# A change to a kernel

A Trainium2 kernel in Tile. Each change is traced through the code before it is run; then its result is given, and at the end why.

## The inputs

From the reference program:

~~~python
kernel_name = 'mk_conv_seq_d2_conv_nchw128_9ff37a'
~~~

The reference program's inputs, by name, type and shape:

~~~text
x: float32 [16, 128, 56, 56]
L0_conv_pos_w: float32 [128, 1, 3, 3]
L0_conv_pos_b: float32 [128]
L0_conv_ln1_g: float32 [128]
L0_conv_ln1_b: float32 [128]
L0_conv_qkv_w: float32 [128, 384]
L0_conv_qkv_b: float32 [384]
L0_conv_lepe_w: float32 [128, 1, 5, 5]
L0_conv_lepe_b: float32 [128]
L0_conv_wo_w: float32 [128, 128]
L0_conv_wo_b: float32 [128]
L0_conv_ln2_g: float32 [128]
L0_conv_ln2_b: float32 [128]
L0_conv_mlp_w1: float32 [128, 384]
L0_conv_mlp_b1: float32 [384]
L0_conv_mlp_w2: float32 [384, 128]
L0_conv_mlp_b2: float32 [128]
L1_conv_conv_w: float32 [128, 128, 3, 3]
L1_conv_conv_b: float32 [128]
L1_conv_gn_w: float32 [128]
L1_conv_gn_b: float32 [128]
L1_conv_in_proj_w: float32 [64, 16]
L1_conv_conv1d_w: float32 [32, 1, 4]
L1_conv_conv1d_b: float32 [32]
L1_conv_x_proj_w: float32 [33, 32]
L1_conv_dt_proj_w: float32 [32, 1]
L1_conv_dt_proj_b: float32 [32]
L1_conv_A_log: float32 [32, 16]
L1_conv_D: float32 [32]
L1_conv_out_proj_w: float32 [16, 32]
~~~

## The kernel

This version passes the check below. Parts that the changes do not touch are left out, as marked.

~~~python
from contextlib import ExitStack
from functools import partial
import numpy as np
import concourse.bass as bass
import concourse.tile as tile
from concourse import mybir
from concourse._compat import with_exitstack
F32 = mybir.dt.float32
U32 = mybir.dt.uint32
AF = mybir.ActivationFunctionType
ALU = mybir.AluOpType
AX = mybir.AxisListType
PSUM = bass.MemoryType.PSUM
P = 128
H = W = 56
HW = H * W
WIN = 7
NW = WIN * WIN
WP = 64
BLK = 448
NBLK = HW // BLK
HEADS = 4
HD = 32
TOPK = 4
HID = 384
SCALE = P ** -0.5
LN_EPS = 1e-6
GN_EPS = 1e-5
EXP_LN = "natural_log_exp_and_others"
SILU = "silu_and_others"
_PERM = np.concatenate([np.arange(0, P, 2), np.arange(1, P, 2)])
def _vectors(cols):
    return np.ascontiguousarray(np.stack(cols, axis=1))
# ... lines 34 to 47 left out
def _layer0_constants():
    mean = np.full((P, P), 1.0 / P, np.float32)
    return {"k_ident": np.eye(P, dtype=np.float32), "k_mean": mean, "k_centre": np.eye(P, dtype=np.float32) - mean}
_J, _L4, _D8 = np.arange(P) // 32, np.arange(P) // 8 % 4, np.arange(P) % 8
_D = 8 * _J + _D8
def _layer1_arrays(w):
# ... lines 54 to 68 left out
    xp = w["x_proj_w"]
    same = _L4[:, None] == _L4[None, :]
    wv = np.where(same, xp[0][_D][:, None], np.float32(0))
    wbc = np.zeros((P, 2, 4, 16), np.float32)
    alog = np.zeros((P, 4, 16, 8), np.float32)
# ... lines 74 to 94 left out
def _layer1_constants():
    group = _PERM // 32
    gmask = (group[:, None] == group[None, :]).astype(np.float32) / 32.0
    amask = np.zeros((P, 4, 16, 8), np.float32)
    sel = np.zeros((16, 8, 4, 4, 8), np.float32)
# ... lines 100 to 114 left out
def _load(nc, pool, ap, name):
    t = pool.tile(list(ap.shape), F32, tag=name, name=name)
    nc.sync.dma_start(t, ap)
    return t
def _act_set(tc, name):
    tc.keep_in_program_order(tc.nc.scalar.preload_act_table_set(name))
def _chain(tc, start):
    last = {}
    for i in tc.nc.cur_bb.bb.instructions[start:]:
        before = last.get(i.engine)
        if before is not None:
            tc.add_manual_dep(
                i, before, mybir.DependencyInfo(mybir.DependencyClass.NoSync, mybir.DependencyReason.DATA),
                reason="program order",
            )
        last[i.engine] = i.name
class Convolution:
    def __init__(self, nc, pool, t, x1):
        self.nc, self.t, self.x1, self.tails = nc, t, x1, {}
        self.pad = pool.tile([P, H + 2, W + 2], F32, tag="pad", name="pad")
        self.second = pool.tile([P, H + 2, W + 2], F32, tag="y", name="y")
        self.y = self.second.rearrange("c h w -> c (h w)")
        self.weights = pool.tile([P, 9, P], F32, tag="conv", name="conv")
        self.vec = pool.tile(list(t["b_vec"].shape), F32, tag="vec1", name="vec1")
        self.tails[0] = pool.tile([P, 64], F32, tag="tail0", name="tail_0")
    def bring(self):
        self.nc.sync.dma_start(self.weights, self.t["b_conv"])
        self.nc.sync.dma_start(self.vec, self.t["b_vec"])
    def load(self, b):
        self.nc.sync.dma_start(self.pad[:, 1 : H + 1, 1 : W + 1], self.x1[b].rearrange("c (h w) -> c h w", w=W))
    def taps(self, bank, i, taps):
        for k in taps:
            dy, dx = divmod(k, 3)
            self.nc.tensor.matmul(
                bank[:, 0:BLK], lhsT=self.weights[:, k, :],
                rhs=self.pad[:, 8 * i + dy : 8 * i + dy + 8, dx : dx + W], start=(k == 0), stop=(k == 8),
            )
    def keep(self, bank, b, i):
        y, tail, at, bias = self.y, self.tails[b], i * BLK, self.vec[:, 0:1]
        def put(dst, rows, src):
            self.nc.scalar.activation(dst[rows], bank[rows, src], AF.Identity, bias=bias[rows])
        lo, hi = slice(0, 64), slice(64, P)
        if i == NBLK - 1:
            put(y[:, at : HW - 64], lo, slice(0, BLK - 64))
            put(tail, lo, slice(BLK - 64, BLK))
        else:
            put(y[:, at : at + BLK], lo, slice(0, BLK))
        if i == 0:
            put(tail, hi, slice(0, 64))
            put(y[:, 0 : BLK - 64], hi, slice(64, BLK))
        else:
            put(y[:, at - 64 : at + BLK - 64], hi, slice(0, BLK))
@with_exitstack
def layer0(ctx: ExitStack, tc: tile.TileContext, x, t, x1, conv):
    nc = tc.nc
    NB = x.shape[0]
    AHEAD = 5
    OPS = [("begin", 0)] + [(kind, k) for k in range(1, 8) for kind in ("product", "sum")]
    xv = x.rearrange("b (c two) h w -> b two c h w", two=2)
    cst = ctx.enter_context(tc.tile_pool(name="l0c", bufs=1))
    w1 = ctx.enter_context(tc.tile_pool(name="l0w1", bufs=1))
    w2 = ctx.enter_context(tc.tile_pool(name="l0w2", bufs=2))
    w3 = ctx.enter_context(tc.tile_pool(name="l0w3", bufs=3))
    w6 = ctx.enter_context(tc.tile_pool(name="l0w6", bufs=AHEAD + 1))
    banks = ctx.enter_context(tc.tile_pool(name="l0p", bufs=1, space=PSUM))
    pads = (conv.pad, conv.second)
    for pad in pads:
        for edge in (pad[:, 0, :], pad[:, H + 1, :], pad[:, :, 0], pad[:, :, W + 1]):
            nc.gpsimd.memset(edge, 0.0)
    pos = _load(nc, cst, t["a_pos"], "pos")
    ident = _load(nc, cst, t["k_ident"], "ident0")
    for rows in (slice(0, 27), slice(27, H)):
        for two in range(2):
            nc.sync.dma_start(
                pads[0][64 * two : 64 * two + 64, 1 + rows.start : 1 + rows.stop, 1 : W + 1], xv[0, two][:, rows]
            )
    lep = _load(nc, cst, t["a_lepe"], "lep")
    vec = _load(nc, cst, t["a_vec"], "vec0")
    mean = _load(nc, cst, t["k_mean"], "mean")
    centre = _load(nc, cst, t["k_centre"], "centre")
    wqkv = _load(nc, cst, t["a_qkv"], "wqkv")
    wm1 = _load(nc, cst, t["a_w1"], "wm1")
    wo = _load(nc, cst, t["a_wo"], "wo0")
    wm2 = _load(nc, cst, t["a_w2"], "wm2")
    pos_b, ln1_g, ln1_b, lepe_b, wo_b, ln2_g, ln2_b, mlp_b2 = (vec[:, i : i + 1] for i in range(8))
    def bank(name):
        return banks.tile([P, 512], F32, tag=name, name=name)
    g0, ptt, pvt, po, *sums_ = (bank(k) for k in ("g0", "ptt", "pvt", "po", "lepe0", "lepe1"))
    ps = banks.tile([P, 2, 512], F32, tag="ps", name="ps")
    nc.vector.tensor_scalar_add(pos[:, 4:5], pos[:, 4:5], 1.0)
    diag = conv.weights
    for k in range(9):
        nc.vector.tensor_scalar_mul(diag[:, k, :], ident, pos[:, k : k + 1])
    eps = cst.tile([P, 1], F32, tag="eps0", name="eps0")
    nc.vector.memset(eps, LN_EPS)
    zero = cst.tile([P, 1], F32, tag="zero0", name="zero0")
    nc.vector.memset(zero, 0.0)
    vpads = [cst.tile([P, 12, W + 4], F32, tag=f"vpad{k}", name=f"vpad{k}") for k in range(3)]
    for v in vpads:
        nc.gpsimd.memset(v, 0.0)
    images = [{"b": b, "xh": {}, "y2": {}, "q": {}} for b in range(NB)]
    held = {}
    def load(b, two):
        nc.sync.dma_start(pads[b % 2][64 * two : 64 * two + 64, 1 : H + 1, 1 : W + 1], xv[b, two])
    def tap(im, i, k):
        dy, dx = divmod(k, 3)
        return pads[im["b"] % 2][:, 8 * i + dy : 8 * i + dy + 8, dx : dx + W]
    def fresh(im, i):
        pool = w3 if i in (0, 1, 2, NBLK - 1) else w2
        im["xh"][i] = pool.tile([P, BLK], F32, tag=f"xh{i}", name=f"xh_{im['b']}_{i}")
    def spread_taps(im, i, at, taps):
        if taps[0] == 0:
            fresh(im, i)
        for k in taps:
            nc.tensor.matmul(
                at[:, 0:BLK], lhsT=diag[:, k, :], rhs=tap(im, i, k), start=(k == 0), stop=(k == 8),
                skip_group_check=True,
            )
        if taps[-1] == 8:
            nc.scalar.activation(im["xh"][i], at[:, 0:BLK], AF.Identity, bias=pos_b)
    def begin(im, i, engine):
        fresh(im, i)
        out = im["xh"][i].rearrange("c (h w) -> c h w", w=W)
        engine.tensor_scalar(out, tap(im, i, 0), pos[:, 0:1], pos_b, ALU.mult, ALU.add)
    def position(im, i, taps):
        out = im["xh"][i].rearrange("c (h w) -> c h w", w=W)
        for k in taps:
            nc.vector.scalar_tensor_tensor(out, tap(im, i, k), pos[:, k : k + 1], out, ALU.mult, ALU.add)
    def beside(im, i, op):
        kind, k = OPS[op]
        if kind == "begin":
            begin(im, i, nc.gpsimd)
        elif kind == "product":
            held["tap"] = w1.tile([P, BLK], F32, tag="tap", name=f"tap_{im['b']}_{i}_{k}")
            out = held["tap"].rearrange("c (h w) -> c h w", w=W)
            nc.gpsimd.tensor_scalar(out, tap(im, i, k), pos[:, k : k + 1], zero, ALU.mult, ALU.add)
        else:
            nc.gpsimd.tensor_add(im["xh"][i], im["xh"][i], held["tap"])
    def centred(at, im, i):
        held["pc"] = at[:, 0:BLK]
        nc.tensor.matmul(held["pc"], lhsT=centre, rhs=im["xh"][i], start=True, stop=True)
    def squared(n):
        sq = held["sq"] = w1.tile([P, BLK], F32, tag="sq", name=f"sq_{n}")
        nc.scalar.activation(sq, held["pc"], AF.Square)
    def variance(at):
        held["pv"] = at[:, 0:BLK]
        nc.tensor.matmul(held["pv"], lhsT=mean, rhs=held["sq"], start=True, stop=True)
    def deviation(n):
        rstd = held["rstd"] = w1.tile([P, BLK], F32, tag="rstd", name=f"rstd_{n}")
        nc.scalar.activation(rstd, held["pv"], AF.Ln, bias=eps)
        nc.scalar.activation(rstd, rstd, AF.Exp, scale=-0.5)
    by_row = "c (r w x) -> c w r x"
    def windows(im, i):
        n = f"{im['b']}_{i}"
        y = held["y"] = w1.tile([P, BLK], F32, tag="y1", name=f"y1_{n}")
        nc.vector.tensor_mul(
            y.rearrange("c (w r x) -> c w r x", w=WIN, r=8),
            held["pc"].rearrange(by_row, r=8, w=WIN),
            held["rstd"].rearrange(by_row, r=8, w=WIN),
        )
        if i == 0:
            im["sum"] = w2.tile([P, NW], F32, tag="ysum", name=f"ysum_{n}")
            im["kv"] = w2.tile([P, NW, WP, 2], F32, tag="kv", name=f"kv_{n}")
        nc.vector.tensor_reduce(
            im["sum"][:, WIN * i : WIN * i + WIN], y.rearrange("c (w p) -> c w p", p=WP), AX.X, ALU.add
        )
    def project(at, s):
        held["pq", s] = at[:, 0:BLK]
        nc.tensor.matmul(at[:, 0:BLK], lhsT=wqkv[:, s, :], rhs=held["y"], start=True, stop=True)
    def keep(im, i, s):
        src = held["pq", s].rearrange("c (w p) -> c w p", p=WP)
        if s == 0:
            q = im["q"][i] = w1.tile([P, WIN, WP], F32, tag=f"q{i}", name=f"q_{im['b']}_{i}")
            nc.scalar.activation(q, src, AF.Identity, bias=bias[:, 0:1], scale=SCALE)
        else:
            kv = im["kv"][:, WIN * i : WIN * i + WIN, :, s - 1]
            nc.scalar.activation(kv, src, AF.Identity, bias=bias[:, s : s + 1])
    def sums(im):
        b = im["b"]
        for s in range(2):
            nc.tensor.matmul(g0[:, 64 * s : 64 * s + NW], lhsT=wqkv[:, s, :], rhs=im["sum"], start=True, stop=True)
        qs = held["qs"] = w1.tile([P, 2, NW], F32, tag="qs", name=f"qs_{b}")
        for s, scale in ((0, SCALE), (1, 1.0)):
            nc.scalar.activation(
                qs[:, s, :], g0[:, 64 * s : 64 * s + NW], AF.Identity, bias=bias64[:, s : s + 1], scale=scale
            )
    def route(im):
        b, qs = im["b"], held["qs"]
        out = g0[0:NW, 128 : 128 + NW]
        nc.tensor.matmul(out, lhsT=qs[:, 0, :], rhs=qs[:, 1, :], start=True, stop=True)
        logits = w1.tile([NW, NW], F32, tag="logits", name=f"logits_{b}")
        nc.vector.tensor_copy(logits, out)
        top = w1.tile([NW, 8], F32, tag="top", name=f"top_{b}")
        ix = im["ix"] = w2.tile([NW, 8], U32, tag="ix", name=f"ix_{b}")
        nc.vector.max(top, logits)
        nc.vector.max_index(ix, top, logits)
        nc.vector.tensor_scalar_min(ix, ix, NW - 1)
        line = im["line"] = w1.tile([1, NW, TOPK], U32, tag="line", name=f"line_{b}")
        nc.sync.dma_start(line, ix[:, 0:TOPK])
    def gather(im, w):
        sel = im["sel", w] = w6.tile([P, TOPK, WP, 2], F32, tag="sel", name=f"sel_{im['b']}_{w}")
        if w % 2 == 0:
            n = min(2, NW - w)
            _, im["at"] = nc.values_load_multi_w_load_instructions(
                im["line"][:, w : w + n, :].rearrange("o w j -> o (w j)"), engines=(mybir.EngineType.SP,),
                min_val=0, max_val=NW - 1, skip_runtime_bounds_check_because="the indices are at most 48",
            )
        vs = im["at"][TOPK * (w % 2) :]
        for j in range(TOPK):
            nc.sync.dma_start(
                sel[:, j, :, :].rearrange("c p s -> c (p s)"),
                im["kv"][:, bass.ds(vs[j], 1), :, :].rearrange("c o p s -> c (o p s)"),
            )
    def scores(im, w):
        q, sel = im["q"][w // WIN][:, w % WIN, :], im["sel", w]
        for h in range(HEADS):
            p, s = divmod(h, 2)
            rows = slice(HD * h, HD * h + HD)
            nc.tensor.matmul(
                ps[64 * s : 64 * s + 64, p, 0:256], lhsT=q[rows], rhs=sel[rows, :, :, 0].rearrange("c j p -> c (j p)"), start=True, stop=True
            )
    def largest(im, w):
        st = im["st", w] = w3.tile([P, 3, 2], F32, tag="sst", name=f"sst_{im['b']}_{w}")
        nc.vector.tensor_reduce(st[:, 0, :], ps[:, :, 0:256], AX.X, ALU.max, negate=True)
    def exponentials(im, w):
        st = im["st", w]
        im["e", w] = [w3.tile([P, 256], F32, tag=f"e{p}", name=f"e{p}_{im['b']}_{w}") for p in range(2)]
        for p, e in enumerate(im["e", w]):
            nc.scalar.activation(
                e, ps[:, p, 0:256], AF.Exp, bias=st[:, 0, p : p + 1], accum_out=st[:, 1, p : p + 1]
            )
    def inverse(im, w):
        st = im["st", w]
        nc.vector.reciprocal(st[:, 2, :], st[:, 1, :])
    def weights(im, w):
        for p, e in enumerate(im["e", w]):
            nc.gpsimd.tensor_scalar(e, e, im["st", w][:, 2, p : p + 1], zero, ALU.mult, ALU.add)
    def transpose_values(im, w):
        for k in range(w, w + (1 if w % WIN == WIN - 1 else 2)):
            sel = im["sel", k]
            for h in range(2):
                at = P * (2 * (k - w) + h)
                nc.tensor.transpose(
                    pvt[:, at : at + P], sel[:, 2 * h : 2 * h + 2, :, 1].rearrange("c j p -> c (j p)"), ident
                )
    def keep_values(im, w):
        v = w2.tile([P, 2, 2, P], F32, tag="v", name=f"v_{im['b']}_{w}")
        n = 1 if w % WIN == WIN - 1 else 2
        nc.scalar.copy(v[:, 0:n].rearrange("k n h c -> k (n h c)"), pvt[:, 0 : 2 * P * n])
        for k in range(n):
            im["v", w + k] = v[:, k]
    def transpose_weights(im, w):
        for p, e in enumerate(im["e", w]):
            for h in range(2):
                nc.tensor.transpose(
                    ptt[:, P * (2 * p + h) : P * (2 * p + h + 1)], e[:, h * P : (h + 1) * P], ident
                )
    def keep_weights(im, w):
        at = im["att", w] = w2.tile([P, 2, 2, P], F32, tag="att", name=f"att_{im['b']}_{w}")
        nc.scalar.copy(at.rearrange("k p h q -> k (p h q)"), ptt)
    def attend(im, w):
        at, v = im["att", w], im["v", w]
        out = po[:, (w % WIN) * WP : (w % WIN + 1) * WP]
        for h in range(2):
            for head in range(HEADS):
                p, s = divmod(head, 2)
                rows = slice(HD * head, HD * head + HD)
                nc.tensor.matmul(
                    out[rows], lhsT=v[:, h, rows], rhs=at[:, p, h, s * WP : (s + 1) * WP],
                    start=(h == 0), stop=(h == 1), skip_group_check=True,
                )
    def vpad(im, r):
        return vpads[(im["b"] * NBLK + r) % 3]
    def surround(im, r):
        v = vpad(im, r)
        def put(lines, i, rows):
            nc.gpsimd.tensor_copy(
                v[:, lines, 2 : W + 2].rearrange("c r (w x) -> c w r x", x=8),
                im["kv"][:, WIN * i : WIN * i + WIN, :, 1].rearrange("c w (r x) -> c w r x", x=8)[:, :, rows, :],
            )
        put(slice(2, 10), r, slice(0, 8))
        if r == 0:
            nc.gpsimd.memset(v[:, 0:2, :], 0.0)
        else:
            put(slice(0, 2), r - 1, slice(6, 8))
        if r == NBLK - 1:
            nc.gpsimd.memset(v[:, 10:12, :], 0.0)
        else:
            put(slice(10, 12), r + 1, slice(0, 2))
    def convolve(im, r, k):
        v = vpad(im, r)
        acc = sums_[(im["b"] * NBLK + r) % 2][:, 0:BLK].rearrange("c (h w) -> c h w", w=W)
        dy, dx = divmod(k, 5)
        src = v[:, dy : dy + 8, dx : dx + W]
        if k == 0:
            nc.vector.tensor_scalar(acc, src, lep[:, 0:1], lepe_b, ALU.mult, ALU.add)
            return
        out = acc
        if k == 24:
            lepe = im["lepe", r] = w2.tile([P, BLK], F32, tag="lepe", name=f"lepe_{im['b']}_{r}")
            out = lepe.rearrange("c (h w) -> c h w", w=W)
        nc.vector.scalar_tensor_tensor(out, src, lep[:, k : k + 1], acc, ALU.mult, ALU.add)
    def collect(im, r):
        o = held["o"] = w1.tile([P, BLK], F32, tag="o", name=f"o_{im['b']}_{r}")
        nc.vector.tensor_add(
            o.rearrange("c (r w x) -> c r w x", r=8, w=WIN),
            po[:, 0:BLK].rearrange("c (w r x) -> c r w x", w=WIN, r=8),
            im["lepe", r].rearrange("c (r w x) -> c r w x", r=8, w=WIN),
        )
    def project_out(at):
        held["pw"] = at[:, 0:BLK]
        nc.tensor.matmul(held["pw"], lhsT=wo, rhs=held["o"], start=True, stop=True)
    def residual(im, r):
        xh = im["xh"][r]
        nc.vector.scalar_tensor_tensor(xh, held["pw"], wo_b, xh, ALU.add, ALU.add)
    def second(im, r):
        y2 = im["y2"][r] = w1.tile([P, BLK], F32, tag=f"y2{r}", name=f"y2_{im['b']}_{r}")
        nc.vector.tensor_mul(y2, held["pc"], held["rstd"])
    hidden = (ps[:, 0, :], pvt, ptt)
    def expand(im, i, s):
        if s == 0:
            im["hid", i] = w2.tile([P, 3, BLK], F32, tag="hid", name=f"hid_{im['b']}_{i}")
        ph = hidden[s][:, 0:BLK]
        nc.tensor.matmul(ph, lhsT=wm1[:, s, :], rhs=im["y2"][i], start=True, stop=True)
        nc.scalar.activation(im["hid", i][:, s, :], ph, AF.Gelu, bias=bias[:, 3 + s : 4 + s])
    def contract(im, i, k):
        pm = (g0, po)[k % 2][:, 0:BLK]
        for s in range(3):
            nc.tensor.matmul(pm, lhsT=wm2[:, s, :], rhs=im["hid", i][:, s, :], start=(s == 0), stop=(s == 2))
        r = w3.tile([P, BLK], F32, tag="r", name=f"r_{im['b']}_{i}")
        nc.vector.scalar_tensor_tensor(r, pm, mlp_b2, im["xh"][i], ALU.add, ALU.add)
        nc.sync.dma_start(x1[im["b"]][:, i * BLK : (i + 1) * BLK], r)
    TAPS = (4, 2, 2, 3, 3, 3, 2)
    slot = [0]
    def convolve_on(count):
        for at in range(slot[0], slot[0] + count):
            r = at // 25
            r -= (r - at) % 2
            if 0 <= r < NB * NBLK:
                convolve(images[r // NBLK], r % NBLK, (at - 25 * r) // 2)
        slot[0] += count
    ROUND = NBLK * len(OPS)
    LEAD, FIRST = 41, 20
    ENDS = ((7, 15, 23, 30, 38, 45), (1, 5, 15, 26, 36, 45))
    begun = [ROUND]
    def beside_to(n, count):
        if n < NB:
            while begun[0] < n * ROUND + count:
                at = begun[0] % ROUND
                beside(images[begun[0] // ROUND], at // len(OPS), at % len(OPS))
                begun[0] += 1
    def open_step(im, t):
        scores(im, t)
        largest(im, t)
    def step(im, nxt, t):
        r, c = divmod(t, WIN)
        b = im["b"]
        n = f"{b}_{t}"
        out, row = (im, r - 1) if r else (images[b - 1], NBLK - 1)
        old, new = r > 0 or b > 0, nxt is not None
        if t + AHEAD < NW:
            gather(im, t + AHEAD)
        if t == 0 and early and not new:
            conv.load(0)
        if t in (20, 24) and b + 2 < NB:
            load(b + 2, t // 4 - 5)
        if c < 3 and new and r:
            keep(nxt, r - 1, c)
        if c == 2 and old:
            residual(out, row)
        if c == 3 and old:
            squared(n)
        if c == 4 and old:
            deviation(n)
        if c == 5 and new:
            squared(n)
        if c == 6 and new:
            deviation(n)
        if t > 0 or b == 0:
            open_step(im, t)
        if t > 1:
            attend(im, t - 2)
        if c == 1 and r:
            collect(im, r - 1)
        if c == 4 and old:
            second(out, row)
        if c == 6 and new:
            windows(nxt, r)
        convolve_on(TAPS[c] - 1)
        if new:
            ends, lead = (ENDS[1], LEAD) if b else (ENDS[0], FIRST)
            if t in ends:
                position(nxt, 1 + ends.index(t), (8,))
            if t < 45:
                beside_to(b + 1, lead + -(-(ROUND - lead) * (t + 1) // 45))
            else:
                beside_to(b + 2, 3 * (t - 44) // 2)
        exponentials(im, t)
        inverse(im, t)
        if t in (1, 8, 17, 27):
            surround(im, 3 + (1, 8, 17, 27).index(t))
        if t in (36, 44) and new:
            surround(nxt, (t - 36) // 8)
        weights(im, t)
        if c == 1 and new and r:
            project(g0, 2)
        waits = c in (1, 4, 6)
        if not waits:
            piece(im, nxt, out, row, c, r)
        if t > 0:
            transpose_weights(im, t - 1)
            keep_weights(im, t - 1)
        if c % 2 == 0:
            transpose_values(im, t)
            keep_values(im, t)
        convolve_on(1)
        if waits:
            piece(im, nxt, out, row, c, r)
    def piece(im, nxt, out, row, c, r):
        old, new = r > 0 or im["b"] > 0, nxt is not None
        if c == 0 and new and r:
            project(g0, 1)
        if c == 1 and old:
            project_out(pvt)
        if early and not new:
            first(r if c > 4 else r - 1, {5: (0, 1, 2), 6: (3, 4), 0: (5, 6, 7), 1: (8,)}.get(c, ()))
        if c == 2 and old:
            centred(g0, out, row)
        if c == 3 and old:
            variance(pvt)
        if c == 4 and new:
            centred(g0, nxt, r)
        if c == 5 and new:
            variance(pvt)
        if c == 6 and new:
            project(g0, 0)
    early = NB > 2
    def first(i, taps):
        if i >= 0 and taps:
            conv.taps(g0, i, taps)
            if taps[-1] == 8:
                conv.keep(g0, 0, i)
    def mlp(im, nxt):
        b, last = im["b"], NBLK - 1
        blocks = [(images[b - 1], last)] if b else []
        blocks += [(im, i) for i in range(last)]
        far = images[b + 2] if b + 2 < NB else None
        if nxt:
            keep(nxt, last, 0)
        _act_set(tc, "gelu_and_others")
        count = len(blocks)
        for m in range(count + 1):
            if m == 0:
                attend(im, NW - 2)
            if m == 1:
                attend(im, NW - 1)
                collect(im, last)
                if nxt:
                    sums(nxt)
            if m < count:
                expand(*blocks[m], 0)
                expand(*blocks[m], 1)
            if m == 0:
                transpose_weights(im, NW - 1)
                keep_weights(im, NW - 1)
                if nxt:
                    for s in (1, 2):
                        project(g0, s)
                        keep(nxt, last, s)
                convolve_on(10)
                beside_to(b + 2, 12)
                if nxt:
                    surround(nxt, 2)
                elif early:
                    first(last, range(5, 9))
            if m < count:
                expand(*blocks[m], 2)
            if m == 1 and nxt:
                route(nxt)
            if m == 2 and nxt:
                for w in range(AHEAD):
                    gather(nxt, w)
            if m > 0:
                contract(*blocks[m - 1], m)
            if 1 <= m <= 5:
                convolve_on((7, 7, 6, 6, 6)[m - 1])
            if 1 <= m <= 6:
                beside_to(b + 2, 12 + -(-(LEAD - 12) * m // 6))
            if far and m == 6:
                position(far, 0, (8,))
            if nxt and m == count - 1:
                open_step(nxt, 0)
        _act_set(tc, EXP_LN)
    start = len(nc.cur_bb.bb.instructions)
    _act_set(tc, EXP_LN)
    im = images[0]
    means = {}
    def norm_begun(i):
        centred((g0, ps[:, 0, :])[i % 2], im, i)
        means[i] = held["pc"]
        squared(f"0_{i}")
    for k in range(len(OPS)):
        beside(im, NBLK - 1, k)
    begin(im, 3, nc.vector)
    position(im, 3, range(1, 4))
    spread_taps(im, 0, sums_[1], range(9))
    bias = cst.tile([P, 6], F32, tag="bias", name="bias")
    for i in range(6):
        w, b = (wqkv[:, i, :], ln1_b) if i < 3 else (wm1[:, i - 3, :], ln2_b)
        nc.tensor.matmul(po[:, i : i + 1], lhsT=w, rhs=b, start=True, stop=True)
    norm_begun(0)
    spread_taps(im, 1, sums_[1], range(9))
    if NB > 1:
        load(1, 0)
        load(1, 1)
    nc.vector.tensor_add(bias, po[:, 0:6], vec[:, 8:14])
    nc.vector.tensor_scalar_mul(bias[:, 0:1], bias[:, 0:1], SCALE)
    nc.vector.tensor_scalar_mul(wqkv, wqkv, ln1_g)
    nc.vector.tensor_scalar_mul(wm1, wm1, ln2_g)
    bias64 = cst.tile([P, 2], F32, tag="bias64", name="bias64")
    nc.vector.tensor_scalar_mul(bias64, bias[:, 0:2], float(WP))
    position(im, 3, range(4, 9))
    variance(ptt)
    deviation("0_0")
    norm_begun(1)
    begin(im, 4, nc.vector)
    position(im, 4, (1, 2))
    for i in range(NBLK):
        held["pc"] = means[i]
        windows(im, i)
        if i + 1 < NBLK:
            variance(ptt)
            deviation(f"0_{i + 1}")
        if 0 < i < NBLK - 2:
            if i + 2 == NBLK - 1:
                position(im, i + 2, (8,))
            norm_begun(i + 2)
        if i < 2:
            position(im, 4, range(3 + 3 * i, 6 + 3 * i))
        for s, at in ((0, pvt), (1, po), (2, pvt)):
            project(at, s)
            keep(im, i, s)
        if i in (0, 2):
            spread_taps(im, {0: 2, 2: 5}[i], sums_[1], range(9))
        if i == 0:
            norm_begun(2)
        if i in (1, 2, 3):
            surround(im, i - 1)
        if i > 1:
            if NB > 1:
                beside_to(1, 3 * (i - 1))
            convolve_on((8, 8, 9, 9, 9)[i - 2])
    sums(im)
    route(im)
    for w in range(AHEAD):
        gather(im, w)
    convolve_on(13)
    conv.bring()
    if NB > 1:
        beside_to(1, FIRST)
        position(images[1], 0, (8,))
    for b in range(NB):
        im, nxt = images[b], images[b + 1] if b + 1 < NB else None
        for w in range(NW):
            step(im, nxt, w)
        mlp(im, nxt)
        if b:
            images[b - 1].clear()
    r = NBLK - 1
    project_out(pvt)
    residual(im, r)
    centred(g0, im, r)
    squared("end")
    variance(pvt)
    deviation("end")
    second(im, r)
    _act_set(tc, "gelu_and_others")
    for s in range(3):
        expand(im, r, s)
    contract(im, r, 0)
    _chain(tc, start)
@with_exitstack
def layer1(ctx: ExitStack, tc: tile.TileContext, x1, t, out, conv):
    nc = tc.nc
    NB = out.shape[0]
    outv = out.rearrange("b (c two) h w -> b two c (h w)", two=2)
    cst = ctx.enter_context(tc.tile_pool(name="l1c", bufs=1))
    w1 = ctx.enter_context(tc.tile_pool(name="l1w1", bufs=1))
    w2 = ctx.enter_context(tc.tile_pool(name="l1w2", bufs=2))
    w3 = ctx.enter_context(tc.tile_pool(name="l1w3", bufs=3))
    w4 = ctx.enter_context(tc.tile_pool(name="l1w4", bufs=4))
    dram = ctx.enter_context(tc.tile_pool(name="l1d", bufs=3, space=bass.MemoryType.DRAM))
    ps_a = ctx.enter_context(tc.tile_pool(name="l1pa", bufs=2, space=PSUM))
    ps_x = ctx.enter_context(tc.tile_pool(name="l1px", bufs=1, space=PSUM))
    ps_q = ctx.enter_context(tc.tile_pool(name="l1pq", bufs=1, space=PSUM))
    wx = _load(nc, cst, t["b_wx"], "wx")
    wz = _load(nc, cst, t["b_wz"], "wz")
    wv = _load(nc, cst, t["b_wv"], "wv")
    wbc = _load(nc, cst, t["b_wbc"], "wbc")
    adec = _load(nc, cst, t["b_alog"], "adec")
    mask = _load(nc, cst, t["k_amask"], "amask")
    wo = _load(nc, cst, t["b_wo"], "wo1")
    vec = conv.vec
    ident = _load(nc, cst, t["k_ident"], "ident1")
    gmask = _load(nc, cst, t["k_gmask"], "gmask")
    sel = _load(nc, cst, t["k_sel"], "sel")
    cbm = _load(nc, cst, t["k_cbm"], "cbm")
    gn_w, gn_b, c1_b, d_w, dt_b = (vec[:, i : i + 1] for i in range(1, 6))
    for w, name in ((wx, "b_kx"), (wv, "b_dtw")):
        k = w1.tile(list(w.shape), F32, tag="fold", name=name)
        nc.sync.dma_start(k, t[name])
        nc.vector.tensor_mul(w, w, k)
    nc.scalar.activation(adec, adec, AF.Exp)
    nc.vector.scalar_tensor_tensor(adec, adec, -1.0, mask, ALU.mult, ALU.mult)
    dd = cst.tile([P, P], F32, tag="dd", name="dd")
    nc.vector.tensor_scalar_mul(dd, ident, d_w)
    ends = cst.tile([P, 2, P], F32, tag="ends", name="ends")
    for h in range(2):
        nc.vector.tensor_scalar_mul(ends[:, h, :], ident, vec[:, 6 + h : 7 + h])
    eps = cst.tile([P, 1], F32, tag="eps1", name="eps1")
    nc.vector.memset(eps, GN_EPS)
    neg = cst.tile([P, 1], F32, tag="neg", name="neg")
    nc.vector.memset(neg, -1.0)
    y, tails = conv.y, conv.tails
    pq = [ps_q.tile([P, 512], F32, tag=f"q{k}", name=f"pq{k}") for k in range(2)]
    def convolve(b, i, taps):
        if b not in tails:
            tails[b] = w2.tile([P, 64], F32, tag="tail", name=f"tail_{b}")
        conv.taps(pq[0], i, taps)
        if taps[-1] == 8:
            conv.keep(pq[0], b, i)
    groups = [{"n": f"{b}_{g}", "b": b, "g": g} for b in range(NB) for g in range(NBLK)]
    def own(jp):
        return slice(2 * jp, 2 * jp + 2)
    def sequences(p):
        pt = pq[0][:, :]
        first, g = 7 * p["g"] // 2, p["g"]
        for k in range(4):
            if g == NBLK - 1 and k == 3:
                for r in (0, 64):
                    nc.tensor.matmul(
                        pt[r : r + 64, 384:448], lhsT=tails[p["b"]], rhs=ident[:, r : r + 64],
                        start=True, stop=True,
                    )
            else:
                at = P * (first + k)
                nc.tensor.transpose(pt[:, k * P : (k + 1) * P], y[:, at : at + P], ident)
        p["seq"] = w1.tile([P, BLK], F32, tag="seq", name=f"seq_{p['n']}")
        nc.scalar.copy(p["seq"], pt[:, 64 * (g % 2) : 64 * (g % 2) + BLK])
    def inner(p, which, w, pool, bias):
        p[which] = pool.tile([P, 2, BLK], F32, tag=which, name=f"{which}_{p['n']}")
        _act_set(tc, SILU)
        for h in range(2):
            rows = slice(64 * h, 64 * h + 64) if which == "zs" else slice(0, P)
            nc.tensor.matmul(pq[h][:, 0:BLK], lhsT=w[rows, h, :], rhs=p["seq"][rows], start=True, stop=True)
        for h in range(2):
            nc.scalar.activation(p[which][:, h, :], pq[h][:, 0:BLK], AF.Silu, bias=bias)
    def rate(p, h):
        if h == 0:
            for k in ("dt", "dtx"):
                p[k] = w2.tile([P, 2, BLK], F32, tag=k, name=f"{k}_{p['n']}")
        e, u, ln = (w2.tile([P, BLK], F32, tag=k, name=f"{k}_{p['n']}_{h}") for k in ("e", "u", "ln"))
        p["soft", h] = e, u, ln
        pv = pq[0][:, 0:BLK]
        nc.tensor.matmul(pv, lhsT=wv, rhs=p["xc"][:, h, :], start=True, stop=True)
        nc.scalar.activation(e, pv, AF.Abs, bias=dt_b)
        nc.scalar.activation(p["dt"][:, h, :], pv, AF.Relu, bias=dt_b)
    def rate_exp(p, h):
        e, u, ln = p["soft", h]
        nc.scalar.activation(e, e, AF.Exp, scale=-1.0)
        nc.scalar.activation(u, e, AF.Identity, bias=1.0)
    def rate_log(p, h):
        e, u, ln = p["soft", h]
        nc.scalar.activation(u, u, AF.Identity, bias=neg)
        nc.scalar.activation(ln, e, AF.Ln, bias=1.0)
    def rate_sum(p, h):
        e, u, ln = p["soft", h]
        dt, dtx = p["dt"][:, h, :], p["dtx"][:, h, :]
        nc.gpsimd.tensor_sub(u, u, e)
        nc.gpsimd.tensor_sub(ln, ln, u)
        nc.gpsimd.tensor_add(dt, dt, ln)
        nc.gpsimd.tensor_mul(dtx, dt, p["xc"][:, h, :])
    def gate(p, k):
        pb = pq[k][:, 0:BLK]
        for h in range(2):
            nc.tensor.matmul(
                pb[64 * h : 64 * h + 64], lhsT=wbc[:, k, :], rhs=p["xc"][:, h, :], start=True, stop=True
            )
        s = p["gate", k] = w1.tile([P, BLK], F32, tag="bc"[k] + "s", name=f"{'bc'[k]}s_{p['n']}")
        nc.scalar.copy(s, pb)
        d = p["dram", k] = dram.tile([16, 8, BLK], F32, tag="d" + "bc"[k], name=f"d{'bc'[k]}_{p['n']}")
        nc.sync.dma_start(d.rearrange("s l n -> l s n"), s)
    def bring(p, k, tokens):
        n = len(tokens)
        tile_ = w3.tile([P, 2, BLK], F32, tag="bc"[k] + "b", name=f"{'bc'[k]}b_{p['n']}_{tokens[0]}")
        src = p["dram", k][:, tokens[0] : tokens[0] + n, :].rearrange("s l n -> s (l n)")
        nc.sync.dma_start(
            tile_[:, 0:n, :].rearrange("p l n -> p (l n)"), src.unsqueeze(1).to_broadcast([16, 8, n * BLK])
        )
        for i, l in enumerate(tokens):
            p["gate", k, l] = tile_[:, i, :]
    def product(p):
        p["cb"] = p["gate", 1]
        nc.gpsimd.tensor_mul(p["cb"], p["gate", 0], p["gate", 1])
    def direct(p):
        nc.tensor.matmul(pq[0][:, 0:BLK], lhsT=cbm, rhs=p["cb"], start=True, stop=True)
        p["cbs"] = w1.tile([P, BLK], F32, tag="cbs", name=f"cbs_{p['n']}")
        nc.scalar.copy(p["cbs"], pq[0][:, 0:BLK])
    def direct_mul(p):
        p["ud"] = w1.tile([P, 2, BLK], F32, tag="ud", name=f"ud_{p['n']}")
        nc.gpsimd.tensor_mul(p["ud"], p["dtx"], p["cbs"].unsqueeze(1).to_broadcast([P, 2, BLK]))
    px = {}
    def decay(p, l, jp):
        h, l4 = divmod(l, 4)
        a = p["a", l, jp] = ps_a.tile([P, 2, 512], F32, tag="a", name=f"a_{p['n']}_{l}_{jp}")[:, :, 0:BLK]
        for k in range(2):
            rows = slice(32 * (2 * jp + k), 32 * (2 * jp + k) + 32)
            nc.tensor.matmul(a[:, k, :], lhsT=adec[rows, l4, :], rhs=p["dt"][rows, h, :], start=True, stop=True)
    def decay_exp(p, l, jp):
        nc.scalar.activation(p["a", l, jp], p["a", l, jp], AF.Exp)
    def spread(p, l, jp):
        h, l4 = divmod(l, 4)
        x = ps_x.tile([P, 2, 512], F32, tag="x", name=f"x_{p['n']}_{l}_{jp}")[:, :, 0:BLK]
        for k in range(2):
            rows = slice(32 * (2 * jp + k), 32 * (2 * jp + k) + 32)
            nc.tensor.matmul(x[:, k, :], lhsT=mask[rows, l4, :], rhs=p["dtx"][rows, h, :], start=True, stop=True)
        px["x"] = x
    def inject(p, l, jp):
        if jp == 0:
            p["h", l] = w4.tile([P, 4, BLK], F32, tag="h", name=f"h_{p['n']}_{l}")
        weight = p["gate", 0, l].unsqueeze(1).to_broadcast([P, 2, BLK])
        nc.vector.tensor_mul(p["h", l][:, own(jp), :], px["x"], weight)
    def advance(p, l, jp):
        a, before = p["a", l, jp], p["h", l - 1][:, own(jp), :]
        if l == 7:
            if jp == 0:
                p["h", l] = w4.tile([P, 4, BLK], F32, tag="h", name=f"h_{p['n']}_{l}")
            nc.vector.tensor_mul(p["h", l][:, own(jp), :], a, before)
        else:
            nc.vector.tensor_mul(a, a, before)
    def complete(p, l, jp):
        if l < 7:
            h = p["h", l][:, own(jp), :]
            nc.vector.tensor_add(h, p["a", l, jp], h)
    def weigh(p, l):
        c = p["c", l] = w4.tile([P, 4, BLK], F32, tag="cst", name=f"cst_{p['n']}_{l}")
        nc.gpsimd.tensor_mul(c, p["h", l], p["gate", 1, l].unsqueeze(1).to_broadcast([P, 4, BLK]))
    def gather(p, l):
        h, l4 = divmod(l, 4)
        py = pq[1][:, 0:BLK]
        for j in range(4):
            nc.tensor.matmul(
                py[32 * j : 32 * j + 32], lhsT=sel[:, l4, :], rhs=p["c", l][:, j, :],
                start=False, stop=(l % 4 == 3), skip_group_check=True,
            )
    def skip(p, h):
        nc.tensor.matmul(
            pq[1][:, 0:BLK], lhsT=dd, rhs=p["xc"][:, h, :], start=True, stop=False, skip_group_check=True
        )
        nc.tensor.matmul(
            pq[1][:, 0:BLK], lhsT=ends[:, h, :], rhs=p["ud"][:, h, :], start=False, stop=False, skip_group_check=True
        )
    def collect(p, h):
        if h == 0:
            p["ym"] = w1.tile([P, 2, BLK], F32, tag="ym", name=f"ym_{p['n']}")
        nc.vector.tensor_mul(p["ym"][:, h, :], pq[1][:, 0:BLK], p["zs"][:, h, :])
    xrs = {}
    def project_out(p, part):
        b, g, ym = p["b"], p["g"], p["ym"]
        if g == 0 and part == 0:
            xrs[b] = w2.tile([P, HW], F32, tag="xr", name=f"xr_{b}")
# ... lines 886 to 888 left out
        def product(at, out, cols):
            for h in range(2):
                if out is None:
                    dst = po[64 * h : 64 * h + 64, at : at + 64]
                else:
                    dst = po[out, at + 64 * h : at + 64 * h + 64]
                nc.tensor.matmul(dst, lhsT=ym[:, h, cols], rhs=wo, start=True, stop=True)
# ... lines 896 to 899 left out
        rows = slice(64 * odd, 64 * odd + 64)
        product(384, rows if g < NBLK - 1 else None, slice(0, 64) if odd else slice(384, 448))
        nc.scalar.copy(xr[:, P * whole : P * whole + 3 * P], po[:, 0 : 3 * P])
        if g < NBLK - 1:
# ... lines 904 to 908 left out
    def statistics(b, i):
        if i == 0:
            norms[b] = (
                w2.tile([P, NBLK, 6], F32, tag="stats", name=f"stats_{b}"),
                w2.tile([P, 2], F32, tag="mv", name=f"mv_{b}"),
                w2.tile([P, 6], F32, tag="gst", name=f"gst_{b}"),
            )
        stats, mv, gst = norms[b]
        nc.vector.bn_stats(stats[:, i, :], xrs[b][:, i * BLK : (i + 1) * BLK])
        if i == NBLK - 1:
            nc.vector.bn_aggr(mv, stats)
    def group_mean(b, bank):
        stats, mv, gst = norms[b]
        nc.tensor.matmul(pq[bank][:, 0:1], lhsT=gmask, rhs=mv[:, 0:1], start=True, stop=True)
        nc.scalar.copy(gst[:, 0:1], pq[bank][:, 0:1])
    def deviation(b):
        stats, mv, gst = norms[b]
        nc.gpsimd.tensor_sub(gst[:, 1:2], mv[:, 0:1], gst[:, 0:1])
        nc.gpsimd.tensor_mul(gst[:, 1:2], gst[:, 1:2], gst[:, 1:2])
        nc.gpsimd.tensor_add(gst[:, 1:2], gst[:, 1:2], mv[:, 1:2])
    def group_var(b, bank):
        stats, mv, gst = norms[b]
        nc.tensor.matmul(pq[bank][:, 0:1], lhsT=gmask, rhs=gst[:, 1:2], start=True, stop=True)
        nc.scalar.activation(gst[:, 2:3], pq[bank][:, 0:1], AF.Ln, bias=eps)
        nc.scalar.activation(gst[:, 3:4], gst[:, 2:3], AF.Exp, scale=-0.5)
    def affine(b):
        stats, mv, gst = norms[b]
        nc.gpsimd.tensor_mul(gst[:, 4:5], gst[:, 3:4], gn_w)
        nc.gpsimd.tensor_mul(gst[:, 5:6], gst[:, 0:1], gst[:, 4:5])
        nc.gpsimd.tensor_sub(gst[:, 5:6], gn_b, gst[:, 5:6])
    half = HW // 2
    def residual(b, k):
        pool, tag = (w2, "xr") if b == NB - 1 and k == 1 else (w1, "res")
        res = norms[b, k] = pool.tile([P, half], F32, tag=tag, name=f"res_{b}_{k}")
        nc.sync.dma_start(res[0:64], x1[b][0:64, k * half : (k + 1) * half])
        if k == 0:
            nc.sync.dma_start(res[64:P], x1[b][64:P, 64 : half + 64])
        else:
            nc.sync.dma_start(res[64:P, 0 : half - 64], x1[b][64:P, half + 64 : HW])
            nc.sync.dma_start(res[64:P, half - 64 : half], x1[b][64:P, 0:64])
    def normalise(b, k):
        gst, xr = norms[b][2], xrs[b][:, k * half // 4 : (k + 1) * half // 4]
        nc.scalar.activation(xr, xr, AF.Silu, bias=gst[:, 5:6], scale=gst[:, 4:5])
    def store(b, k, q):
        part = slice(q * half // 2, (q + 1) * half // 2)
        xr = xrs[b][:, k * half : (k + 1) * half][:, part]
        nc.gpsimd.tensor_add(xr, xr, norms[b, k][:, part])
        if k == q == 1:
            xr = xrs[b]
            nc.sync.dma_start(outv[b, 0], xr[0:64])
            nc.sync.dma_start(outv[b, 1, :, 64:HW], xr[64:P, 0 : HW - 64])
            nc.sync.dma_start(outv[b, 1, :, 0:64], xr[64:P, HW - 64 : HW])
    def finish(b):
        gst = norms[b][2]
        _act_set(tc, SILU)
        for k in range(2):
            out, res = xrs[b][:, k * half : (k + 1) * half], norms[b, k]
            for q in range(2):
                part = slice(q * half // 2, (q + 1) * half // 2)
                nc.scalar.activation(out[:, part], out[:, part], AF.Silu, bias=gst[:, 5:6], scale=gst[:, 4:5])
                nc.vector.tensor_add(res[:, part], res[:, part], out[:, part])
            at = k * half
            nc.sync.dma_start(outv[b, 0, :, at : at + half], res[0:64])
            if k == 0:
                nc.sync.dma_start(outv[b, 1, :, 64 : half + 64], res[64:P])
            else:
                nc.sync.dma_start(outv[b, 1, :, half + 64 : HW], res[64:P, 0 : half - 64])
                nc.sync.dma_start(outv[b, 1, :, 0:64], res[64:P, half - 64 : half])
    def work(i, k):
        def at(n):
            return groups[n] if 0 <= n < len(groups) else None
        p, nxt, far, prev = at(i), at(i + 1), at(i + 2), at(i - 1)
        pe, dve, pool = [], [], []
        if prev:
# ... lines 983 to 991 left out
            if prev["g"] == NBLK - 1:
                if k == 12 and b < NB - 1:
                    residual(b, 0)
        two = at(i - 2)
        if prev and prev["g"] % 2 and k == 13:
            dve.append(partial(statistics, prev["b"], prev["g"] - 1))
        if two and (two["g"] % 2 or two["g"] == NBLK - 1) and k == 0:
            dve.append(partial(statistics, two["b"], two["g"]))
        if two and two["g"] == NBLK - 1:
            b = two["b"]
            if k == 3:
                pool.append(partial(deviation, b))
        three = at(i - 3)
        if three and three["g"] == NBLK - 1:
            if k == 1:
                pe.insert(0, partial(group_var, three["b"], 0))
            if k == 2:
                pool.append(partial(affine, three["b"]))
                if three["b"] == NB - 1:
                    pool.append(partial(finish, three["b"]))
        eighth = []
        for n in range(3, 7):
            past = at(i - n)
            if past and past["g"] == NBLK - 1 and past["b"] < NB - 1 and k in (4, 12):
                eighth.append(partial(normalise, past["b"], 2 * (n - 3) + k // 12))
        for n in range(4, 8):
            past = at(i - n)
            if past and past["g"] == NBLK - 1 and past["b"] < NB - 1 and k == 2:
                pool.append(partial(store, past["b"], (n - 4) // 2, n % 2))
                if n == 5:
# ... lines 1022 to 1041 left out
        if nxt:
# ... lines 1043 to 1062 left out
            if k == 13 and not p:
                pe.append(partial(direct, nxt))
        if p and k in (5, 6, 7, 8, 9) and p["b"] + 1 < NB:
            taps = {5: (0, 1), 6: (2, 3), 7: (4,), 8: (5, 6), 9: (7, 8)}[k]
            pe.append(partial(convolve, p["b"] + 1, p["g"], taps))
        if p and p["g"] == NBLK - 1 and k == 11 and p["b"] + 2 < NB:
            conv.load(p["b"] + 2)
        if two and two["g"] == NBLK - 1 and k == 2:
            pe.append(partial(group_mean, two["b"], 0))
        if far:
            if k == 11:
# ... lines 1074 to 1079 left out
    def state_step(i, k):
        i, k = i + k // 14, k % 14
        return (groups[i], 1 + k // 2, k % 2) if i < len(groups) else None
    def input_step(i, k):
        i, k = i + k // 14, k % 14
        return (groups[i], k // 2, k % 2) if i < len(groups) else None
    start = len(nc.cur_bb.bb.instructions)
    if NB < 3:
        conv.load(0)
        for i in range(NBLK):
            convolve(0, i, range(9))
    if NB > 1:
        conv.load(1)
    for i in range(-2, len(groups) + 3):
        for k in range(14):
            now = 0 <= i < len(groups)
            pe, dve, pool = work(i, k)
            inputs = input_step(i, k + 4) if now or (i == -1 and k >= 10) else None
            further = input_step(i, k + 5) if now or (i == -1 and k >= 9) else None
            decays = state_step(i, k + 2) if now or (i == -1 and k >= 12) else None
            if now:
                advance(*state_step(i, k))
# ... lines 1102 to 1121 left out
def network(ctx: ExitStack, tc: tile.TileContext, t, out):
    NB = out.shape[0]
    dram = ctx.enter_context(tc.tile_pool(name="dram", bufs=1, space=bass.MemoryType.DRAM))
    x1 = [dram.tile([P, HW], F32, tag=f"x1_{b}", name=f"x1_{b}") for b in range(NB)]
    conv = Convolution(tc.nc, ctx.enter_context(tc.tile_pool(name="conv", bufs=1)), t, x1)
    layer0(tc, t["x"], t, x1, conv)
    layer1(tc, x1, t, out, conv)
def kernel(**inputs):
# ... lines 1130 to 1144 left out
    for name, a in arrays.items():
        t[name] = nc.dram_tensor(name, a.shape, mybir.dt.from_np(a.dtype), kind="ExternalInput").ap()
    out = nc.dram_tensor("out", x.shape, F32, kind="ExternalOutput").ap()
# ... lines 1148 to 1152 left out
~~~

## The check

Each version is built for the chip and then run in the instruction-level simulator with its race detector on. The run must end, and the outputs must be finite and agree with the reference within bounds. A version can fail by a data race, a semaphore race, a deadlock, NaN or inf, wrong values, a read of memory that it has not written, or a refusal by the build. The simulator fills memory that was never written with NaN and refuses most reads of bytes that still belong to an earlier tile. Tile gives a tile its slot at its first write; tiles of one tag take their slots in the order in which the code first writes them, while other ready work may be reordered; a deadlock over slots is found when the kernel is built.

## Change 1, to the kernel above

~~~diff
--- before.py
+++ after.py
@@ -214,8 +214,11 @@
         nc.gpsimd.memset(v, 0.0)
     images = [{"b": b, "xh": {}, "y2": {}, "q": {}} for b in range(NB)]
     held = {}
-    def load(b, two):
-        nc.sync.dma_start(pads[b % 2][64 * two : 64 * two + 64, 1 : H + 1, 1 : W + 1], xv[b, two])
+    def load(b, two, half=None):
+        lo, hi = (0, H) if half is None else (half * H // 2, (half + 1) * H // 2)
+        nc.sync.dma_start(
+            pads[b % 2][64 * two : 64 * two + 64, 1 + lo : 1 + hi, 1 : W + 1], xv[b, two][:, lo:hi]
+        )
     def tap(im, i, k):
         dy, dx = divmod(k, 3)
         return pads[im["b"] % 2][:, 8 * i + dy : 8 * i + dy + 8, dx : dx + W]
@@ -454,7 +457,7 @@
                 convolve(images[r // NBLK], r % NBLK, (at - 25 * r) // 2)
         slot[0] += count
     ROUND = NBLK * len(OPS)
-    LEAD, FIRST = 41, 20
+    LEAD, FIRST = 41, 26
     ENDS = ((7, 15, 23, 30, 38, 45), (1, 5, 15, 26, 36, 45))
     begun = [ROUND]
     def beside_to(n, count):
@@ -476,8 +479,8 @@
             gather(im, t + AHEAD)
         if t == 0 and early and not new:
             conv.load(0)
-        if t in (20, 24) and b + 2 < NB:
-            load(b + 2, t // 4 - 5)
+        if t in ((20, 24) if b else (30, 34, 38, 42)) and b + 2 < NB:
+            load(b + 2, t // 4 - 5) if b else load(2, t // 4 % 2, t // 8 % 2)
         if c < 3 and new and r:
             keep(nxt, r - 1, c)
         if c == 2 and old:
@@ -637,6 +640,7 @@
     variance(ptt)
     deviation("0_0")
     norm_begun(1)
+    spread_taps(im, 2, sums_[1], range(9))
     begin(im, 4, nc.vector)
     position(im, 4, (1, 2))
     for i in range(NBLK):
@@ -654,10 +658,10 @@
         for s, at in ((0, pvt), (1, po), (2, pvt)):
             project(at, s)
             keep(im, i, s)
-        if i in (0, 2):
-            spread_taps(im, {0: 2, 2: 5}[i], sums_[1], range(9))
         if i == 0:
             norm_begun(2)
+        elif i < 3:
+            spread_taps(im, 5, sums_[1], range(5 * i - 5, min(5 * i, 9)))
         if i in (1, 2, 3):
             surround(im, i - 1)
         if i > 1:
~~~

### Trace

1. The diff, hunk by hunk.
 - `load` gains `half=None`. It writes rows `1+lo : 1+hi` of `pads[b % 2]` from `xv[b, two][:, lo:hi]` on the sync queue.
 - `FIRST` goes from 20 to 26. This is the count of gpsimd `beside` operations of image 1 done before the steps; it touches the `xh0`, `xh1` and `tap` tags.
 - For b = 0 the loads of image 2 move from t = 20, 24 to t = 30, 34, 38, 42, as quarters of `pads[0]`.
 - `spread_taps(im, 2, sums_[1], range(9))` moves from the end of trip i = 0 to before the loop: bank `lepe1`, tag `xh2`.
 - `spread_taps` for block 5 is split over trips i = 1 and i = 2: bank `lepe1`, tag `xh5`.

2. Bounds of `load`. With `H` = 56, half 0 gives `0 * 56 // 2` = 0 to 28, and half 1 gives 28 to `2 * 56 // 2` = 56. The destinations are pad rows 1..28 and 29..56, columns 1..56. The source shape is [64, 28, 56] and the destination shape is the same. With `half=None` the rows are 1..56, exactly as before. Rows 0 and 57 and columns 0 and 57, zeroed once by the gpsimd memsets, are never overwritten by `load`. The HWDGE split over 64 partitions gives 16 engines with 4 × 28 row runs each, far from 65,535 descriptors.

3. Do the four calls cover four different quarters? The call is `load(2, t // 4 % 2, t // 8 % 2)`.
 - t = 30: 7 % 2 = 1, 3 % 2 = 1, so two = 1, half = 1.
 - t = 34: 8 % 2 = 0, 4 % 2 = 0, so (0, 0).
 - t = 38: 9 % 2 = 1, 4 % 2 = 0, so (1, 0).
 - t = 42: 10 % 2 = 0, 5 % 2 = 1, so (0, 1).
 All four pairs occur once. The condition parses as `(load(b+2, ...) if b else load(2, ...))` under the `if`. For b > 0 the times 20 and 24 give two = 0 and 1 with `half` None, as before.

4. Does anything traced before t = 42 of image 0 read image 2 from `pads[0]`? Such a read would get image 0's pixels, since dependencies follow the traced order. Readers go through `tap`. In `step` with b = 0, `position(nxt, ...)` and `beside_to(b + 1, ...)` are image 1, in `pads[1]`. The bound of `beside_to(1, ...)` must not run past 105, as `begun` would spill into image 2. At t = 44 it is 26 + ceil(79 × 45 / 45) = 105, exactly `ROUND`. The `while` then stops at `begun` = 210. Image 2 starts with `beside_to(b + 2, 3 * (t - 44) // 2)` at t = 45, count 1. That is three steps after the last quarter, and the tracked read-after-write makes it wait for the DMAs that bring the rows it reads. `position(far, 0, (8,))` is later still, in `mlp`.

5. The other direction: does a load overwrite pixels of image 0 still needed? Image 0's last tap reads are in the prologue: `spread_taps` block 5 at i = 2 and `position(im, 6, (8,))` at i = 4. All precede the steps. For the last image `conv.load(0)` also writes `pads[0]`; it is at t = 0 of image NB − 1, at least two images after these loads, and the image 2 reads finish during b = 1 at the latest. The later load times leave that order untouched.

6. `FIRST` = 26 against `ENDS[0]`. There are 15 `OPS`, so `ROUND` = 105. Before the prologue call, `beside_to(1, 3 * (i - 1))` at i = 6 reaches 15, which is all of block 0. The call with 26 runs operations 15..25, that is block 1, operations 0..10. Operation 10 is a "sum", so no `tap` tile is left half used. In `step`, `position(nxt, n, (8,))` comes before that step's `beside_to`, so the count is 26 + ceil(79·t/45).
 - t = 7: 39, block 1 needs 30.
 - t = 15: 53, block 2 needs 45.
 - t = 23: 67, needs 60.
 - t = 30: 79, needs 75.
 - t = 38: 93, needs 90.
 - t = 45: 105, needs 105.
 Every block has its first eight taps before tap 8. `centred(g0, nxt, r)` comes at t = 7r + 4 (11, 18, 25, 32, 39, 46), after each of those.

7. Could the earlier `xh1` operations of image 1 meet a slot cycle? `fresh` takes `xh1` from `w3` with three slots, and only images 0 and 1 are live, so there is no wait. Image 1's pixels come from `load(1, 0)` and `load(1, 1)`, issued before the prologue loop. Blocks 3..5 in `w2` hold images 0 and 1 in two slots, and image 2 reaches at most 41 operations (block 2) before `contract` of image 0 releases its blocks.

8. Block 2 moved earlier. PE writes `sums_[1]` with k = 0 `start=True` to k = 8, reading `diag`, and ScalarE evacuates to `xh2`. The preceding user of the bank is block 1, evacuated by its own Identity activation traced earlier, so the first new matmul waits on that read. `diag` is `conv.weights`, overwritten only by `conv.bring()` after the loop. The pixel rows for block 2 are 16..25 of the pad, within the initial load. `norm_begun(2)` at the end of i = 0 reads `xh[2]`, now complete sooner. The helper does not touch `held`, so `held["sq"]` from `norm_begun(1)` survives to `variance(ptt)` in trip 0, and `means[1]` stays in `ps[:, 0, :]`.

9. The split of block 5. At i = 1, `range(0, min(5, 9))` = 0..4: `taps[0] == 0` calls `fresh`, and k = 0 starts the group. At i = 2, `range(5, min(10, 9))` = 5..8: k = 8 stops it and `taps[-1] == 8` evacuates. All nine taps occur once. Trip 0 takes the `if` branch and trips 3..6 take neither.

10. Does anything write bank `lepe1` while that group is open? A `start` there would clear its bits, as the Trainium skill's PSUM page says, and a VectorE write would damage the sum. Between the halves come `surround(im, 0)` on gpsimd, then trip 2's `windows`, `variance(ptt)`, `norm_begun(4)` into g0, and `project` into `pvt`/`po`. None names `sums_[1]`. `convolve_on(8)` at i = 2 follows the second half; slots 0..7 give only r = 0 (even slots, bank `lepe0`), odd slots giving r = −1. The first r = 1 slot is 25, in trip 5 (slots 25..33), long after the evacuation. The group therefore accumulates undisturbed.

11. Is `xh5` ready for its reader? `norm_begun(i + 2)` reads block 5 at i = 3. The activation is traced at i = 2. Its tile is created at i = 1 but first written at i = 2, in a two-slot tag with no earlier user, so no cycle forms.

12. Engine order: `_chain` fixes program order on each engine, and each new edge points to an earlier traced instruction, so these edges by themselves make nothing wait on something later. The only readers of `pads[0]` that the sync queue's new loads wait for are those of the prologue. Identity bias activations were already in use under this table set.

13. Weighing: no fault was found. The riskiest new access is the half-finished accumulation of block 5 in `lepe1` across trips 1 and 2. It is closed by the slot counts of step 10, with r = 1 first at slot 25. Next is the late quarter load of `pads[0]` at t = 42, closed by the bound reaching exactly 105 at t = 44. The forecast is a pass.

Verdict before the run: it passes the check (chance of passing: 94 in 100).

### Result

The version passed the check. It also gave the right result on a Trainium2 chip.

## Why change 1 passed

A near version read memory that it had not written, or went out of bounds:

~~~text
RuntimeError: Attempt to read data for sbuf tensor xh_0_5_296 (id: 54) accessed memory that's uninitialized
~~~

From that version to this one:

~~~diff
--- before.py
+++ after.py
@@ -661,6 +661,6 @@
         if i == 0:
             norm_begun(2)
-        elif i < 4:
-            spread_taps(im, 5, sums_[1], range(3 * i - 3, 3 * i))
+        elif i < 3:
+            spread_taps(im, 5, sums_[1], range(5 * i - 5, min(5 * i, 9)))
         if i in (1, 2, 3):
             surround(im, i - 1)
~~~

The change could most easily break at block 5's nine taps, now spread over trips. `spread_taps` creates `xh5` at the first tap but writes it only under `if taps[-1] == 8`. In the loop, `norm_begun(i + 2)` stands before the `elif` branch, so trip 3 reads block 5 through `centred` before anything later in that trip. `elif i < 3` with `range(5 * i - 5, min(5 * i, 9))` runs taps 0 to 4 in trip 1 and taps 5 to 8 in trip 2. The evacuating activation is therefore issued one trip before the read.

The near version had `range(3 * i - 3, 3 * i)` under `elif i < 4`: taps 0–2, 3–5 and 6–8 in trips 1, 2 and 3. Its activation came after trip 3's `norm_begun(5)`, which matches the message about uninitialized `xh_0_5_296`. The message names the tensor but not the reader. The code shows that first read as the `centred` matmul. The deciding rule, that a read traced ahead of a tile's first writer finds the tile unwritten, comes from the code order and the message.

Between the halves, nothing writes bank `lepe1`: the convolution first uses it at slot 25, in trip 5.

The trace in hindsight. The forecast was right. Step 11 decided it: the activation falls in trip 2 and the read in trip 3, the very margin the near version lost. Step 13 ranked the open group in `lepe1` as riskier; step 10 closes that too. Recounted: the beside counts 39, 53, 67, 79, 93 and 105 meet the needs 30 to 105, and the four load calls cover four different quarters. The simulator pass and the correct chip result agree with the closed doubts about load order, slots and the split accumulation, for the tested run. No step rested on left-out lines.

To carry over. When a multi-part accumulation is spread over loop trips, find the trip and the position within it where the last part writes the result, and compare that with the first reader in the same loop body.
